# A change to a kernel

A Trainium2 kernel in raw Bass. Each change is traced through the code before it is run; then its result is given, and at the end why.

## The inputs

From the reference program:

~~~python
kernel_name = 'mk_recurrent_d2_jaxref_r8_1ba477'
~~~

The reference program's inputs, by name, type and shape:

~~~text
L0_attn_x: float32 [1, 2048, 256]
L0_attn_W_qkv: float32 [768, 256]
L0_attn_W_out: float32 [256, 256]
L0_ffn_weight: float32 [256, 256]
L0_ffn_bias: float32 [256]
L1_attn_qkv_w: float32 [768, 256]
L1_attn_qkv_b: float32 [768]
L1_attn_out_w: float32 [256, 256]
L1_attn_out_b: float32 [256]
L1_attn_alibi_slopes: float32 [16]
L1_ffn_gate_w: float32 [8, 256]
L1_ffn_gate_b: float32 [8]
L1_ffn_w1: float32 [8, 512, 256]
L1_ffn_b1: float32 [8, 512]
L1_ffn_w2: float32 [8, 256, 256]
L1_ffn_b2: float32 [8, 256]
~~~

## The kernel

This version passes the check below. Parts that the changes do not touch are left out, as marked.

~~~python
from contextlib import ExitStack
import concourse.bass as bass
from concourse import mybir
F32, F16, BF16, I32 = mybir.dt.float32, mybir.dt.float16, mybir.dt.bfloat16, mybir.dt.int32
ALU = mybir.AluOpType
ACT = mybir.ActivationFunctionType
AX = mybir.AxisListType
P = 128
S, D = 2048, 256
H, HD = 16, 16
KK = D // P
NT = S // P
CH = 512
NC = S // CH
TC = CH // P
E, I = 8, 256
WS = 16.0
# ... lines 18 to 35 left out
TOTAL = PAIRS * PER_PAIR
QUADS = 4
RING = 8
LEAD = 44
# ... lines 40 to 44 left out
def chunk_end(m):
    return PER_PAIR * (m // NC) + OFF[m % NC] + TILES[m % NC]
# ... lines 47 to 59 left out
TURN_AT = {chunk_end(m) - 1 + (17, 17, 11, 5)[m] if m < NC else chunk_end(m) - 1 + 5: m for m in range(NC * PAIRS)}
HEADS_AT = {chunk_end(m) - 1 + LEAD + 11: m for m in range(NC * PAIRS)}
# ... lines 62 to 65 left out
STEPS = TOTAL + LEAD
# ... lines 67 to 69 left out
ADD_AT = {TOTAL - 10 + 3 * n: t
          for n, t in enumerate([2 * q + r for q in END_PAIRS for r in range(2)])}
GATHERS = NT
GATHER_AT = {PER_PAIR * (PAIRS - 1) + 4 + 4 * n: n for n in range(NT)}
VALUES_AT = {PER_PAIR * p + LEAD + LAG + 3: p for p in range(1, PAIRS - 1)}
# ... lines 75 to 78 left out
def build(nc, x, w_qkv0, w_out0, w_ffn, b_ffn, w_qkv1, b_qk1, b_v1, w_out1, b_out1, slopes, pos_rows, pick,
          masks, ident, table, gate_w, gate_b, w1, b1, w2, b2, out):
    ctx = ExitStack()
    with ctx:
# ... lines 83 to 86 left out
        XO = sb("XO", [P, NT, D])
        ACC = sb("ACC", [P, NT, D])
# ... lines 89 to 92 left out
        VV = sb("VV", [P, NT, D])
# ... lines 94 to 97 left out
        VS = sb("VS", [P, 4, NT, HD + 1])
# ... lines 99 to 107 left out
        MV = sb("MV", [P, NT, 2])
        BST = sb("BST", [P, TC, 6])
        RSTD = sb("RSTD", [P, NT])
        VEPS = sb("VEPS", [P, NT])
        HALF = sb("HALF", [P, NT])
# ... lines 113 to 134 left out
        LG = sb("LG", [P, NT, E])
        TOP = sb("TOP", [P, 4, NT])
        WTS = sb("WTS", [P, 2, NT])
        HOT = sb("HOT", [P, E, NT], BF16)
        SLOT = sb("SLOT", [P, 2, NT], I32)
# ... lines 140 to 144 left out
        EX = ops32[:, 0:2048].rearrange("p (m n) -> p m n", m=4)
        RE = ops32[:, 2048:4096].rearrange("p (m n) -> p m n", m=4)
        PH = ops32[:, 4096:6144].rearrange("p (m n) -> p m n", m=4)
        KV = ops32[:, 6144:7168].rearrange("p (m n) -> p m n", m=2)
# ... lines 149 to 160 left out
        RT = u32[:, 0:512].rearrange("p (a t e) -> p a t e", a=4, t=NT)
# ... lines 162 to 167 left out
        TAB = pr32[:, S + D:S + D + E * NT + 8 + 24 + E * E]
# ... lines 169 to 203 left out
        x1_dram = nc.dram_tensor("x1_rows", (P, NT, D), F32, kind="Internal").ap()
        PS = [ctx.enter_context(nc.psum_tensor(f"bank{i}", [P, CH], F32)) for i in range(8)]
# ... lines 206 to 216 left out
        xth, xtl, proj, relus = (
            sem("xth"), sem("xtl"), sem("proj"), sem("relus"))
        phi_k, phi_q, scan_k, v_read, scan_kv = (
            sem("phi_k"), sem("phi_q"), sem("scan_k"), sem("v_read"), sem("scan_kv"))
        nd2, numden, rcp, outT = (
            sem("nd2"), sem("numden"), sem("rcp"), sem("outT"))
# ... lines 223 to 267 left out
        def wait(eng, semaphore, count):
            if not (isinstance(count, int) and count <= 0):
                eng.wait_ge(semaphore, count)
# ... lines 271 to 281 left out
        def _(sp):
# ... lines 283 to 328 left out
            sp.wait_ge(phi_q, 2 * NC)
            sp.wait_ge(scan_kv, 2 * NC)
            sp.wait_ge(numden, 2 * NC)
# ... lines 332 to 349 left out
            for h in range(4):
                sp.dma_start(OPS[ROWS_MAX, h, 1, :].rearrange("j (q t) -> j q t", q=NT),
                             UNITS[:, :].unsqueeze(1).broadcast_to([3, NT, P])).then_inc(ones_in, 16)
# ... lines 353 to 359 left out
            def fetch_block(b):
# ... lines 361 to 363 left out
                if b == 0:
                    sp.wait_ge(sorting, EXPERTS_KNOWN)
                    sp.wait_ge(x_scattered, 16 * 2 * NT)
                    sp.wait_ge(v_ps, NT)
# ... lines 368 to 380 left out
            for n in range(STEPS):
# ... lines 382 to 385 left out
                p, rest = divmod(n - LEAD - 1, PER_PAIR)
# ... lines 387 to 394 left out
            for n, pair in enumerate(END_PAIRS):
# ... lines 396 to 398 left out
            sp.wait_ge(out_st, 16 * (NT // 2))
        @block.gpsimd
        def _(pool):
# ... lines 402 to 420 left out
            def front(c):
                for m in range(2):
                    wait(pool, phi_q, 2 * c + m + 1)
                    wait(pool, scan_k, 2 * c + m + 1)
                    wait(pool, outT, 2 * c)
                    pool.tensor_tensor(DEN[:, m, :], PH[:, 2 + m, :], KC[:, m, :], ALU.mult).then_inc(nd2, 1)
                    wait(pool, scan_kv, 2 * c + m + 1)
                    pool.tensor_tensor(NUM[:, m, :], PH[:, 2 + m, :], KVC[:, m, :], ALU.mult).then_inc(numden, 1)
            def back(c):
                for r in range(2):
                    wait(pool, gate_mid, 2 * c + r + 1)
                    xs = XO[:, ds(TC * c + 2 * r, 2), :].rearrange("p t d -> p (t d)")
                    pool.tensor_tensor(xs, xs, GT[:, r, :], ALU.add).then_inc(x1_add, 1)
                if c:
                    rstd(NC + c, ds(TC * c - TC, TC))
            front(0)
            for c in range(NC - 1):
                front(c + 1)
                back(c)
            back(NC - 1)
            rstd(2 * NC, ds(TC * (NC - 1), TC))
            def head_values(h):
                pool.tensor_copy(VS[:, h % 4, :, 0:HD], VV[:, :, HD * h:HD * h + HD]).then_inc(vs_ready, 1)
            nought = NIL[:, 0:1].unsqueeze(1).broadcast_to([P, 2, TC])
            def maxima(m):
                par = m % 2
                pool.wait_ge(row_max, m + 1)
                pool.tensor_tensor(NP[:, par, :, 0, :], NM[:, par, :, :], nought, ALU.add).then_inc(max_part, 1)
                pool.wait_ge(max_part, 5 * m + 1)
                pool.tensor_tensor(NR[:, par, 0, :, :], NM[:, par, :, :], NP[:, par, :, 0, :], ALU.subtract).then_inc(max_part, 1)
                pool.wait_ge(max_part, 5 * m + 2)
                pool.tensor_tensor(NP[:, par, :, 1, :], NR[:, par, 0, :, :], nought, ALU.add).then_inc(max_part, 1)
                pool.wait_ge(max_part, 5 * m + 3)
                pool.tensor_tensor(NR[:, par, 1, :, :], NR[:, par, 0, :, :], NP[:, par, :, 1, :], ALU.subtract).then_inc(max_part, 1)
                pool.wait_ge(max_part, 5 * m + 4)
                pool.tensor_tensor(NP[:, par, :, 2, :], NR[:, par, 1, :, :], nought, ALU.add).then_inc(max_part, 1)
            pool.wait_ge(v_copied, NT)
            head_values(0)
            head_values(1)
            head_values(2)
            head_values(3)
            def scatter(tiles):
                for t in tiles:
                    pool.wait_ge(xr_low, t // 2 + 1)
                    for a in range(2):
                        pool.indirect_dma_start(
                            out=x_rows, out_offset=bass.IndirectOffsetOnAxis(ap=SLOT[:, a, t:t + 1], axis=0),
                            in_=XT[:, t % TC // 2, t % 2, CH * (t // TC):CH * (t // TC) + CH], in_offset=None).then_inc(x_scattered, 16)
            def gather(n):
                if n == 0:
                    for par in range(2):
                        pool.wait_ge(y_stored[par], 16 * ((BLOCKS + 1 - par) // 2))
                t = list(ADD_AT.values())[n]
                for a in range(2):
                    pool.indirect_dma_start(
                        out=GB[:, n, a, :], out_offset=None, in_=y_rows,
                        in_offset=bass.IndirectOffsetOnAxis(ap=SLOT[:, a, t:t + 1], axis=0)).then_inc(y_gathered[n], 16)
            pool.wait_ge(sorting, PLACED)
            pool.wait_ge(rows_zero, 16 * (SLOTS * BLOCKS // P // 2))
            scatter(range(0, 3))
# ... lines 481 to 488 stand in the diff
                if n in VALUES_AT:
                    p = VALUES_AT[n]
                    pool.wait_ge(pv_done, PER_PAIR // QUADS * p)
                    head_values(2 * p + 2)
                    head_values(2 * p + 3)
                if n in GATHER_AT:
                    gather(GATHER_AT[n])
            pool.wait_ge(x1_in, 16)
            for n, pair in enumerate(END_PAIRS):
                pool.wait_ge(fin_b, n + 1)
                xs = ops32[:, CH * pair:CH * pair + CH]
                pool.tensor_tensor(xs, xs, GT[:, n % 2, :], ALU.add).then_inc(fin_x, 1)
        @block.scalar
        def _(act):
            act.dma_start(STG[:, 0:1536], w_qkv0.rearrange("p k n -> p (k n)")).then_inc(w_in0, 16)
            act.dma_start(IDN[:, :], ident).then_inc(const_in, 16)
            for n, bias in enumerate((b_ffn, b_out1, b_v1, gate_b)):
                rows = slice(D // 8 * n, min(D // 8 * n + D // 8, BROWS))
                act.dma_start(BRW[rows, :], bias.rearrange("o (p n) -> (o p) n", n=8)).then_inc(brow_in, 16)
            act.dma_start(WF[:, :, :], w_ffn).then_inc(w_ffn_in, 16)
            act.dma_start(WO0[:, :, :], w_out0).then_inc(w_out_in, 16)
            act.dma_start(GW[:, :, :], gate_w).then_inc(small_in, 16)
            act.dma_start(BQK[:, :], b_qk1).then_inc(small_in, 16)
            act.dma_start(WO1[:, :, :], w_out1).then_inc(small_in, 16)
            act.dma_start(B1[:, :, :, :], b1).then_inc(small_in, 16)
            act.dma_start(SLB[:, :], slopes).then_inc(small_in, 16)
            act.dma_start(PICK[:, :, :], pick).then_inc(small_in, 16)
            act.wait_ge(w_in0, 16)
            act.activation(W0H[:, :, :].rearrange("p k n -> p (k n)"), STG[:, 0:1536], ACT.Copy, scale=WS).then_inc(w0h, 1)
            def high(c, k0):
                for k in range(KK):
# ... lines 520 to 526 stand in the diff
                    act.wait_ge(small_in, 16 * 6)
                    act.activation(WQH[:, :, 3 * D:], GW[:, :, :], ACT.Copy, scale=WS).then_inc(wq1h, 1)
# ... lines 529 to 535 stand in the diff
                    act.activation(EX[:, m, :], bank[:, :], ACT.Exp, scale=1 / WS)
                    act.activation(RE[:, m, :], bank[:, :], ACT.Relu, scale=1 / WS).then_inc(relus, 1)
            def back(c):
                for r in range(2):
                    wait(act, z_ps, 2 * c + r + 1)
                    if c:
                        wait(act, x1_add, 2 * c - 1 + r)
                    act.activation(GT[:, r, :], PS[6 + r][:, :], ACT.Silu).then_inc(z_read, 1)
            def first_reciprocal(c):
                if c == 0:
                    act.wait_ge(memset_done, 11)
                for m in range(2):
                    act.wait_ge(nd2, 2 * c + m + 1)
                    if c:
                        act.wait_ge(rcp, 4 * c - 2 + 2 * m)
                    act.activation(U[:, m, :], DEN[:, m, :], ACT.Ln, bias=TINY[:, 0:1]).then_inc(rcp_log, 1)
                for m in range(2):
                    act.wait_ge(rcp_log, 2 * c + m + 1)
                    act.activation(U[:, m, :], U[:, m, :], ACT.Exp, scale=-1.0).then_inc(rcp_first, 1)
            def position_rows(eight):
                act.wait_ge(scl, 6)
                act.wait_ge(cast_in, 32)
                for side in range(2):
                    wait(act, rows_kept[side], 16 * eight)
                    act.activation(PROWS[side], POSR[:, side, :], ACT.Copy, scale=SCL[:, side, eight:eight + 1])\
                        .then_inc(rows_made, 1)
            def high_parts(q):
                for e in (2 * q, 2 * q + 1):
                    act.wait_ge(last_in[e % 2] if e >= E - 2 else raw_in[e % 2], 16 if e >= E - 2 else 16 * q + 16)
                    act.activation(W1H[:, 1024 * e:1024 * e + 1024], raw_of(e), ACT.Copy, scale=WS).then_inc(w1h_done, 1)
            front(0)
# ... lines 567 to 578 stand in the diff
            act.wait_ge(scan_kv, 2 * NC)
            act.wait_ge(numden, 2 * NC)
            act.wait_ge(outT, 2 * NC)
            def values(c, tiles):
                for t in tiles:
                    tile = TC * c + t
                    bank = PS[6 + tile % 2]
                    act.wait_ge(v_ps, tile + 1)
                    act.activation(VV[:, tile, :], bank[:, 0:D], ACT.Copy, scale=1 / WS).then_inc(v_copied, 1)
                    act.activation(LG[:, tile, :], bank[:, D:D + E], ACT.Copy, scale=1 / WS).then_inc(lg_copied, 1)
            def part(m, j):
                scale = 1 / WS if m < 2 else SCORE * HD ** -0.5 / WS
                return act.activation(QP[m][:, j, :], PS[2 + m][:, :], ACT.Identity, scale=scale, bias=BQK[:, m:m + 1])
            def rows_high(c):
                act.wait_ge(v_ps, TC * c + TC)
                for r in range(2):
                    act.activation(XT[:, r, :, CH * c:CH * c + D], XN[:, TC * c + 2 * r:TC * c + 2 * r + 2, :],
                                   ACT.Copy).then_inc(xr_high, 1)
            act.wait_ge(gsplit, 1)
            for c in range(NC):
                if c == NC - 1:
                    values(c, range(TC))
                for m in range(4):
                    act.wait_ge(qk_ps, 4 * c + m + 1)
                    wait(act, parts_out[m], 16 * PART_DMAS * c)
                    if c == 0 and m == 0:
                        act.wait_ge(rows_kept[0], 32)
                        act.wait_ge(rows_kept[1], 32)
                    if c == 0 and m == 2:
                        act.wait_ge(x1_add, 2 * NC)
                    part(m, 0).then_inc(qk_p0, 1)
                if c + 1 < NC:
                    high(c + 1, KK * NC)
                if c:
                    rows_high(c - 1)
                for m in range(4):
                    act.wait_ge(qk_s1, 4 * c + m + 1)
                    part(m, 1).then_inc(qk_p1, 1)
                if c + 1 < NC:
                    values(c, range(TC))
                    if c == NC - 2:
                        act.wait_ge(w1l_done, E - 2)
                    high_parts(c + 1)
            rows_high(NC - 1)
            def gate_tanh(b, f):
# ... lines 624 to 629 left out
                act.activation(TH[:, b % 2, half], PS[5][:, 0:SLOTS], ACT.Tanh, scale=0.851 / WS,
# ... lines 631 to 648 left out
            def chunk_out(m):
                act.wait_ge(pv_done, chunk_end(m) // QUADS)
# ... lines 651 to 672 left out
            for n in range(STEPS):
                if n >= LEAD:
                    exponential(n - LEAD)
                    ended = ends_of(n - LEAD - LAG - 2) if n - LEAD >= LAG + 2 else None
# ... lines 677 to 690 left out
            for n in range(len(END_AT), NT // 2):
                end_out(n)
        @block.vector
        def _(dve):
            def norm_stats(c, k0):
# ... lines 696 to 702 left out
                dve.tensor_scalar(VEPS[:, ds(TC * c, TC)], MV[:, ds(TC * c, TC), 1:2].rearrange("p a d -> p (a d)"),
                                  LN_EPS, None, ALU.add).then_inc(var_eps, 1)
            def norm_apply(c, k0):
                dve.wait_ge(rstd_done, k0 + c + 1)
                if k0:
                    dve.wait_ge(xt_ps, KK * (c + 1))
                for t in range(TC):
                    dve.tensor_scalar(XN[:, TC * c + t, :],
                                      XO[:, ds(TC * c + t, 1), :].rearrange("p a d -> p (a d)"),
                                      MV[:, ds(TC * c + t, 1), 0:1].rearrange("p a d -> p (a d)"),
                                      RSTD[:, ds(TC * c + t, 1)], ALU.subtract, ALU.mult).then_inc(xn, 1)
            def low(c, k0):
                for k in range(KK):
                    wait(dve, xth, k0 + KK * c + k + 1)
                    dve.tensor_tensor(XTL[:, k, ds(CH * c, CH)], PS[k][:, :], XTH[:, k, ds(CH * c, CH)],
                                      ALU.subtract).then_inc(xtl, 1)
            def split_biases():
                dve.wait_ge(brow_in, 16 * 4)
                dve.tensor_scalar(BRW[D // 4:, :], BRW[D // 4:, :], WS, None, ALU.mult).then_inc(bias_part, 1)
# ... lines 722 to 727 left out
                dve.wait_ge(bias_part, 4)
                dve.tensor_tensor(BRR[:, 1, :], BRR[:, 0, :], BRP[:, 1, :], ALU.subtract).then_inc(bias_part, 1)
                dve.wait_ge(bias_part, 5)
                dve.tensor_copy(BRP[:, 2, :], BRR[:, 1, :]).then_inc(bias_part, 1)
            for c in range(NC):
                dve.wait_ge(x_in[c], 16)
                norm_stats(c, 0)
                if c == 0:
                    norm_apply(0, 0)
                    dve.wait_ge(w0h, 1)
                    dve.scalar_tensor_tensor(W0L[:, :, :].rearrange("p k n -> p (k n)"), STG[:, 0:1536], WS,
                                             W0H[:, :, :].rearrange("p k n -> p (k n)"),
                                             ALU.mult, ALU.subtract).then_inc(w0l, 1)
                    low(0, 0)
                    dve.wait_ge(w_ffn_in, 16)
                    dve.tensor_reduce(TOP[:, 0, 0:KK], WF[:, :, :], AX.X, ALU.add, apply_absolute_value=True)\
                        .then_inc(ffn_thr, 1)
                    dve.wait_ge(ffn_thr, 1)
                    dve.tensor_scalar(TOP[:, 1, 0:KK], TOP[:, 0, 0:KK], 1.0 / D, 0.7, ALU.mult, ALU.mult)\
                        .then_inc(ffn_thr, 1)
                    dve.wait_ge(ffn_thr, 2)
                    dve.tensor_scalar(TOP[:, 2, 0:KK], TOP[:, 1, 0:KK], -1.0, None, ALU.mult).then_inc(ffn_thr, 1)
                    dve.wait_ge(ffn_thr, 3)
                    for k in range(KK):
                        dve.tensor_scalar(NF[:, k, :], WF[:, k, :], TOP[:, 2, k:k + 1], None, ALU.is_lt).then_inc(ffn_q, 1)
                    dve.wait_ge(ffn_q, 2)
                    for k in range(KK):
                        dve.scalar_tensor_tensor(QF[:, k, :], WF[:, k, :], TOP[:, 1, k:k + 1], NF[:, k, :],
                                                 ALU.is_gt, ALU.subtract).then_inc(ffn_q, 1)
                    dve.wait_ge(ffn_q, 4)
                    dve.tensor_tensor(QF[:, :, :], QF[:, :, :], WF[:, :, :], ALU.subtract).then_inc(ffn_q, 1)
                    dve.wait_ge(ffn_q, 5)
                    dve.tensor_tensor(QF[:, :, :], WF[:, :, :], QF[:, :, :], ALU.add).then_inc(ffn_q, 1)
                    split_biases()
            dve.wait_ge(memset_done, 11)
            def ternary_low():
                for k in range(KK):
                    dve.wait_ge(ffn_h, k + 1)
                    dve.tensor_tensor(FL[:, k, :], PS[6 + k][:, 0:D], FH[:, k, :], ALU.subtract).then_inc(ffn_split, 1)
            def split_next_weights():
                dve.wait_ge(wq1h, 2)
                dve.scalar_tensor_tensor(WQL[:, :, 0:3 * D], STG3, WS, WQH[:, :, 0:3 * D], ALU.mult, ALU.subtract).then_inc(wq1l, 1)
                dve.wait_ge(small_in, 16 * 6)
# ... lines 771 to 782 stand in the diff
                if c == 2:
                    split_next_weights()
                for m in range(2):
                    wait(dve, relus, 4 * c + m + 1)
                    wait(dve, nd2, 2 * c)
                    dve.scalar_tensor_tensor(PH[:, m, :], EX[:, m, :], 1.0, RE[:, m, :], ALU.min, ALU.add)\
                        .then_inc(phi_k, 1)
                    wait(dve, phi_k, 2 * c + m + 1)
                    wait(dve, scan_k, 2 * c)
# ... lines 792 to 800 stand in the diff
                    wait(dve, scan_kv, 2 * c)
# ... lines 802 to 811 stand in the diff
                    dve.scalar_tensor_tensor(DEN[:, m, :], DEN[:, m, :], L0_EPS, U[:, m, :], ALU.add, ALU.mult).then_inc(rcp, 1)
                    dve.wait_ge(rcp, 4 * c + 2 * m + 1)
                    dve.scalar_tensor_tensor(DEN[:, m, :], DEN[:, m, :], 2.0, U[:, m, :], ALU.subtract, ALU.mult).then_inc(rcp, 1)
                    dve.wait_ge(rcp, 4 * c + 2 * m + 2)
                    wait(dve, numden, 2 * c + m + 1)
                    wait(dve, s_ps, 2 * c)
                    dve.scalar_tensor_tensor(OT0[:, m, :], NUM[:, m, :], -1.0, DEN[:, m, :], ALU.mult, ALU.mult).then_inc(outT, 1)
            def gated(c):
                for r in range(2):
                    wait(dve, z_read, 2 * c + r + 1)
                    wait(dve, s_ps, 2 * c + r + 1)
                    dve.scalar_tensor_tensor(GT[:, r, :], PS[6 + r][:, :], HD ** -0.5, GT[:, r, :], ALU.mult, ALU.mult)\
                        .then_inc(gate_mid, 1)
            def next_stats(c):
                wait(dve, x1_add, 2 * c + 2)
                norm_stats(c, NC)
            def prepare():
                dve.wait_ge(small_in, 16 * 6)
                dve.tensor_scalar(SLP[:, 0, :], SLB[:, :], UNIT, None, ALU.mult).then_inc(slope_part, 1)
                dve.wait_ge(slope_part, 1)
                dve.scalar_tensor_tensor(SLR[:, :], SLB[:, :], UNIT, SLP[:, 0, :], ALU.mult, ALU.subtract).then_inc(slope_part, 1)
                dve.wait_ge(slope_part, 2)
                dve.tensor_copy(SLP[:, 1, :], SLR[:, :]).then_inc(slope_part, 1)
                dve.wait_ge(slope_part, 3)
                dve.tensor_tensor(SLR[:, :], SLR[:, :], SLP[:, 1, :], ALU.subtract).then_inc(slope_part, 1)
                dve.wait_ge(slope_part, 4)
                dve.tensor_copy(SLP[:, 2, :], SLR[:, :]).then_inc(slope_part, 1)
                dve.wait_ge(slope_part, 5)
                for side in range(2):
                    dve.tensor_scalar(SCL[:, side, :], SLP[:, 0, :], PICK[:, side, 0:1], PICK[:, side, 3:4],
                                      ALU.mult, ALU.add).then_inc(scl, 1)
                for j in (1, 2):
                    for side in range(2):
# ... lines 845 to 860 stand in the diff
            def scale_biases():
                dve.tensor_scalar(B1S[:, :, 0, :], B1[:, :, 0, :], WS, None, ALU.mult).then_inc(b1_prep, 1)
                dve.tensor_scalar(B1S[:, :, 2, :], B1[:, :, 0, :], 0.851, None, ALU.mult).then_inc(b1_prep, 1)
                dve.tensor_scalar(B1S[:, :, 1, :], B1[:, :, 1, :], 1.0, WS, ALU.add, ALU.mult).then_inc(b1_prep, 1)
            RANK, TMP, FIRST, SECOND = RT[:, 0], RT[:, 1], RT[:, 2], RT[:, 3]
            def rank(c, k):
                tiles = slice(TC * c, TC * c + TC)
                own = LG[:, tiles, :].unsqueeze(3).broadcast_to([P, TC, E, E])
                other = LG[:, tiles, :].unsqueeze(2).broadcast_to([P, TC, E, E])
                lower = TAB[:, E * NT + 32:].rearrange("p (e f) -> p e f", e=E).unsqueeze(1).broadcast_to([P, TC, E, E])
                if c == 0 and k == 0:
                    dve.wait_ge(table_in, 16)
                if k == 0:
                    dve.wait_ge(lg_copied, TC * c + TC)
                wait(dve, ranked, 5 * c + k)
                if k == 0:
                    ins = dve.tensor_tensor(RIVAL, other, own, ALU.is_gt)
                elif k == 1:
                    ins = dve.tensor_tensor(EQUAL, other, own, ALU.is_equal)
                elif k == 2:
                    ins = dve.tensor_tensor(EQUAL, EQUAL, lower, ALU.mult)
                elif k == 3:
                    ins = dve.tensor_tensor(RIVAL, RIVAL, EQUAL, ALU.add)
                else:
                    ins = dve.tensor_reduce(RANK[:, tiles, :], RIVAL, AX.X, ALU.add)
                ins.then_inc(ranked, 1)
            def rows_low(c):
                for r in range(2):
                    dve.wait_ge(xr_high, 2 * c + r + 1)
                    dve.tensor_tensor(XT[:, r, :, CH * c + D:CH * c + 2 * D], XN[:, TC * c + 2 * r:TC * c + 2 * r + 2, :],
                                      XT[:, r, :, CH * c:CH * c + D], ALU.subtract).then_inc(xr_low, 1)
            def low_parts(q):
                for e in (2 * q, 2 * q + 1):
                    dve.wait_ge(w1h_done, e + 1)
                    dve.scalar_tensor_tensor(W1L[:, 1024 * e:1024 * e + 1024], raw_of(e), WS,
                                             W1H[:, 1024 * e:1024 * e + 1024], ALU.mult, ALU.subtract).then_inc(w1l_done, 1)
            norm_apply(1, NC)
            for c in range(NC):
                low_parts(c)
                if c + 1 < NC:
                    low(c + 1, KK * NC)
                if c + 2 < NC:
                    norm_apply(c + 2, NC)
                if c == 0:
                    scale_biases()
                elif c + 1 < NC:
# ... lines 907 to 912 left out
            def glu(b, f):
# ... lines 914 to 916 left out
                dve.scalar_tensor_tensor(GT[:, b % 2, half], TH[:, b % 2, half], 1.0, GT[:, b % 2, half],
                                         ALU.add, ALU.mult).then_inc(glu_done, 1)
            def linear(b, f):
                half = slice(SLOTS * f, SLOTS * f + SLOTS)
                dve.wait_ge(glu_done, 2 * b + f + 1)
                dve.scalar_tensor_tensor(YT[:, b % 2, f, 0:SLOTS], PS[5][:, SLOTS:2 * SLOTS], BB[:, b % 2, 1, f:f + 1],
                                         GT[:, b % 2, half], ALU.add, ALU.mult).then_inc(y_ready, 1)
            def expert_out(b):
                dve.wait_ge(ye_ps, b + 1)
                if b == 0:
                    dve.wait_ge(x_scattered, 16 * 2 * NT)
                if b >= 2:
                    dve.wait_ge(y_stored[b % 2], 16 * (b // 2))
                dve.scalar_tensor_tensor(YB[:, b % 2, :].rearrange("p (q d) -> p q d", d=D),
                                         B2B[:, b % 2:b % 2 + 1, :].broadcast_to([P, 2, D]), 2 * WS ** 2,
                                         PS[7][:, :].rearrange("p (q d) -> p q d", d=D), ALU.mult, ALU.add).then_inc(ye_copied, 1)
            def add_experts(n):
# ... lines 934 to 939 left out
                dve.scalar_tensor_tensor(ACC[:, t, :], GB[:, place, 1, :], WTS[:, 1, t:t + 1],
                                         ACC[:, t, :], ALU.mult, ALU.add).then_inc(y_added, 1)
# ... lines 942 to 944 left out
            STEP8, BLOCK24 = E * NT + 8, E * NT + 32
            found = FSLOT.rearrange("p a t -> p (a t)")[:, 0:24]
            def sort(k):
# ... lines 948 to 952 left out
                elif k == 1:
                    ins = dve.tensor_scalar(SECOND, RANK, 1.0, None, ALU.is_equal)
                elif k == 2:
                    ins = dve.tensor_tensor(HOT[:, :, :], FIRST.rearrange("p t e -> p e t"),
                                            SECOND.rearrange("p t e -> p e t"), ALU.add)
                elif k in (3, 5):
                    ins = dve.tensor_tensor(TMP, (FIRST, SECOND)[k // 2 - 1], LG[:, :, :], ALU.mult)
                elif k in (4, 6):
                    ins = dve.tensor_reduce(TOP[:, k // 2 - 2, :], TMP, AX.X, ALU.add)
                elif k == 7:
                    ins = dve.tensor_tensor(TOP[:, 2, :], TOP[:, 1, :], TOP[:, 0, :], ALU.subtract)
                elif k == 8:
                    dve.wait_ge(count_ps, 1)
                    ins = dve.tensor_tensor_scan(RUN, TAB[:, 0:E * NT], PS[6][:, P:2 * P], 0.0, ALU.mult, ALU.add)
                elif k == 9:
                    ins = dve.tensor_tensor(PLACE, RUN, PS[6][:, P:2 * P], ALU.subtract)
                elif k == 10:
                    ins = dve.tensor_tensor(over, run3[:, :, NT - 1:NT].broadcast_to([P, E, 8]),
                                            TAB[:, E * NT:STEP8].unsqueeze(1).broadcast_to([P, E, 8]), ALU.is_gt)
                elif k == 11:
                    ins = dve.tensor_reduce(NBLK, over, AX.X, ALU.add)
                elif k == 12:
                    ins = dve.tensor_tensor_scan(UPTO, ONES[:, 0:1].broadcast_to([P, E]), NBLK, 0.0, ALU.mult, ALU.add)
                elif k == 13:
                    ins = dve.tensor_tensor(BASE, UPTO, NBLK, ALU.subtract)
                elif k == 14:
                    ins = dve.tensor_tensor(PLACE, PLACE, PS[6][:, 0:P], ALU.add)
                elif k == 15:
                    ins = dve.scalar_tensor_tensor(place3, BASE.unsqueeze(2).broadcast_to([P, E, NT]), float(SLOTS), place3,
                                                   ALU.mult, ALU.add)
                elif k in (16, 18):
                    ins = dve.tensor_tensor(TMP, (FIRST, SECOND)[k // 2 - 8], place3.rearrange("p e t -> p t e"), ALU.mult)
                elif k in (17, 19):
                    ins = dve.tensor_reduce(FSLOT[:, k // 2 - 8, :], TMP, AX.X, ALU.add)
                elif k == 20:
                    ins = dve.tensor_copy(SLOT[:, :, :], FSLOT)
                elif k == 21:
                    ins = dve.tensor_tensor(FULL, UPTO.unsqueeze(1).broadcast_to([P, 24, E]),
                                            TAB[:, STEP8:BLOCK24].unsqueeze(2).broadcast_to([P, 24, E]), ALU.is_le)
                elif k == 22:
                    ins = dve.tensor_reduce(found, FULL, AX.X, ALU.add)
                elif k == 23:
                    ins = dve.tensor_scalar(EXPERT[:, :], found, float(E - 1), None, ALU.min)
                elif k == 24:
                    dve.wait_ge(expd, 1)
                    ins = dve.tensor_scalar(TOP[:, 0, :], TOP[:, 3, :], 1.0, None, ALU.add)
                elif k == 25:
                    ins = dve.reciprocal(TOP[:, 1, :], TOP[:, 0, :])
                elif k == 26:
                    ins = dve.tensor_tensor(TOP[:, 2, :], TOP[:, 3, :], TOP[:, 1, :], ALU.mult)
                else:
                    ins = dve.tensor_scalar(WTS[:, :, :], TOP[:, 1:3, :], 0.5 / WS ** 2, None, ALU.mult)
# ... lines 1005 to 1011 left out
            def row_maxima(m):
                a = ORDER[m % NC]
                dve.wait_ge(a_reduced, chunk_end(m))
# ... lines 1015 to 1019 left out
            def gather_groups(m):
                dve.wait_ge(o_ps, m + 1)
                dve.tensor_reduce(HS[:, m % 2], groups[:, :, :, 0:HD + 1, :], AX.X, ALU.add).then_inc(o_summed, 1)
# ... lines 1023 to 1032 left out
            def end_gate(n):
                dve.wait_ge(fin_th, n + 1)
                wait(dve, fin_x, n - 1)
                dve.scalar_tensor_tensor(GT[:, n % 2, :], TH[:, n % 2, :], 1.0,
                                         ACC[:, 2 * END_PAIRS[n]:2 * END_PAIRS[n] + 2, :].rearrange("p t d -> p (t d)"),
                                         ALU.add, ALU.mult).then_inc(fin_a, 1)
# ... lines 1039 to 1049 left out
            for n in range(STEPS):
# ... lines 1051 to 1062 left out
                if n - 1 in DOWN_AT:
                    expert_out(DOWN_AT[n - 1])
                if n in ADD_AT:
                    add_experts(n)
                if n - 1 in HEADS_AT:
                    m = HEADS_AT[n - 1]
                    if m == 0:
                        dve.wait_ge(x1_spill, 16 * NC)
                    gather_groups(m)
                    inverse(m)
                    divide(m)
                if n - 1 in END_AT:
                    end_gate(END_AT[n - 1])
                if n - 4 in END_AT:
                    end_product(END_AT[n - 4])
            gather_groups(NC * PAIRS - 1)
            inverse(NC * PAIRS - 1)
            divide(NC * PAIRS - 1)
            for n in range(len(END_AT), NT // 2):
                end_gate(n)
                end_product(n)
        @block.tensor
        def _(pe):
            mm = pe.matmul
            def transposes(c, k0):
                pe.wait_ge(xn, TC * (k0 + c) + TC)
                for k in range(KK):
                    for t in range(TC):
                        last = pe.transpose(PS[k][:, P * t:P * t + P],
                                            XN[:, TC * c + t, P * k:P * k + P],
                                            IDN[:, :])
                    last.then_inc(xt_ps, 1)
            def pairs(out, weight, data, weight_first, last=True, first=True):
                for k in range(KK):
                    for j, (wp, dp) in enumerate(((0, 0), (1, 0), (0, 1))):
                        w, d = weight[wp](k), data[dp](k)
                        done = mm(out, w if weight_first else d, d if weight_first else w,
                                  start=first and k == 0 and j == 0, stop=last and k == KK - 1 and j == 2)
                return done
            def x_cols(c):
                return [lambda k: XTH[:, k, ds(CH * c, CH)], lambda k: XTL[:, k, ds(CH * c, CH)]]
            def x_tile(c, t):
                return [lambda k: XTH[:, k, ds(CH * c + P * t, P)], lambda k: XTL[:, k, ds(CH * c + P * t, P)]]
# ... lines 1106 to 1116 stand in the diff
                    pairs(PS[2 + t % 4][:, :], [lambda k: W0H[:, k, cols], lambda k: W0L[:, k, cols]],
                          x_cols(c), True).then_inc(proj, 1)
            def back(c):
                for r in range(2):
                    if c:
                        wait(pe, gate_mid, 2 * c - 1 + r)
                    for q in range(2):
                        mm(PS[6 + r][:, D * q:D * q + D], ONEB[0:3, 0:P], BROW[:, 0:D], start=True, stop=False)
                        last = pairs(PS[6 + r][:, D * q:D * q + D], [lambda k: FH[:, k, :], lambda k: FL[:, k, :]],
                                     x_tile(c, 2 * r + q), False, first=False)
                    last.then_inc(z_ps, 1)
                if c + 2 < NC:
                    transposes(c + 2, 0)
                if c == NC - 1:
                    transposes(0, NC)
                for r in range(2):
                    wait(pe, z_read, 2 * c + r + 1)
                    wait(pe, outT, 2 * c + 2)
                    for q in range(2):
                        for k in range(KK):
                            last = mm(PS[6 + r][:, D * q:D * q + D], OT0[:, k, P * (2 * r + q):P * (2 * r + q) + P],
                                      WO0[:, k, :], start=k == 0, stop=k == KK - 1)
                    last.then_inc(s_ps, 1)
            pe.wait_ge(const_in, 16)
            transposes(0, 0)
            pe.wait_ge(w0l, 1)
            front(0)
            transposes(1, 0)
            pe.wait_ge(ffn_q, 6)
            for k in range(KK):
                for o in range(KK):
                    last = pe.transpose(PS[6 + k][:, P * o:P * o + P], QF[:, o, P * k:P * k + P], IDN[:, :])
                last.then_inc(ffn_t, 1)
            for c in range(NC - 1):
                front(c + 1)
                if c == 0:
                    pe.wait_ge(small_in, 16 * 6)
                    pe.wait_ge(ffn_split, 2)
                    pe.wait_ge(bias_in, 16)
                    pe.wait_ge(w_out_in, 16)
                    pe.wait_ge(memset_done, 11)
                back(c)
            back(NC - 1)
# ... lines 1160 to 1173 left out
            def count_tokens():
                pe.wait_ge(sorting, MARKED)
                pe.wait_ge(gate_mid, 2 * NC)
                pe.wait_ge(lg_copied, NT)
# ... lines 1178 to 1182 left out
            pe.wait_ge(relus, 4 * NC)
# ... lines 1184 to 1329 left out
            def scores(n):
                if n < TOTAL:
                    score_a(n)
                if n == LEAD:
                    pe.wait_ge(w1l_done, E)
                    pe.wait_ge(xr_low, NT // 2)
                if n >= LEAD:
                    score_b(n - LEAD)
                for half in range(2):
                    if n < TOTAL:
                        mask_a(n, half)
                    if n >= LEAD:
                        mask_b(n - LEAD, half)
            for n in range(STEPS):
# ... lines 1344 to 1346 left out
                if n >= LEAD:
                    tile = n - LEAD
                    if tile >= LAG and (tile - LAG) % QUADS == QUADS - 1:
                        values(tile - LAG - QUADS + 1)
                for use in [use for use in BANK7 if use[0] == n]:
# ... lines 1352 to 1356 left out
                    elif use[1] == 1:
# ... lines 1358 to 1372 left out
            for n in range(len(END_AT), NT // 2):
                end_turn(n)
            for n in range(len(END_AT), NT // 2):
# ... lines 1376 to 1379 left out
def _shape_constants():
# ... lines 1381 to 1386 left out
    masks = np.stack(halves + [np.eye(P),
                               np.where(q < k, 1.0, 0.0),
                               -np.eye(P) * WS,
                               -np.eye(P) * WS * HD ** 0.5 / SCORE], 1)
# ... lines 1391 to 1396 left out
    first = np.arange(E * NT) % NT == 0
# ... lines 1398 to 1430 left out
~~~

## The check

Each version is built for the chip and then run in the instruction-level simulator with its race detector on. The run must end, and the outputs must be finite and agree with the reference within bounds. A version can fail by a data race, a semaphore race, a deadlock, NaN or inf, wrong values, a read of memory that it has not written, or a refusal by the build. The simulator fills memory that was never written with NaN and refuses most reads of bytes that still belong to an earlier tile.

## Change 1, to the kernel above

~~~diff
--- before.py
+++ after.py
@@ -481,8 +481,10 @@
             maxima(0)
             scatter(range(3, 6))
             maxima(1)
-            scatter(range(6, NT))
-            for n in range(LEAD, STEPS):
+            scatter(range(6, 11))
+            maxima(2)
+            scatter(range(11, NT))
+            for n in range(chunk_end(2), STEPS):
                 ended = ends_of(n) if n < TOTAL else None
                 if ended is not None:
                     maxima(ended)
@@ -520,7 +522,8 @@
                     wait(act, xt_ps, k0 + KK * c + k + 1)
                     act.activation(XTH[:, k, ds(CH * c, CH)], PS[k][:, :], ACT.Copy).then_inc(xth, 1)
             def front(c):
-                high(c, 0)
+                if c == 0:
+                    high(0, 0)
                 if c == 2:
                     act.wait_ge(w_q1_in, 16)
                     act.activation(WQH[:, :, 0:3 * D], STG3, ACT.Copy, scale=WS).then_inc(wq1h, 1)
@@ -529,7 +532,7 @@
                     high_parts(0)
                 if c == 3:
                     position_rows(0)
-                for n, (m, t) in enumerate(((0, 0), (1, 1), (2, 4), (3, 5))):
+                for n, (m, t) in enumerate(((0, 0), (1, 1), (2, 2), (3, 3))):
                     wait(act, proj, 6 * c + t + 1)
                     wait(act, phi_k if m < 2 else phi_q, 2 * c)
                     bank = PS[2 + t % 4]
@@ -567,12 +570,15 @@
             for k in range(KK):
                 act.wait_ge(ffn_t, k + 1)
                 act.activation(FH[:, k, :], PS[6 + k][:, 0:D], ACT.Copy).then_inc(ffn_h, 1)
+            high(1, 0)
+            first_reciprocal(0)
             for c in range(NC - 1):
                 front(c + 1)
-                first_reciprocal(c)
                 back(c)
+                if c + 2 < NC:
+                    high(c + 2, 0)
+                first_reciprocal(c + 1)
             position_rows(1)
-            first_reciprocal(NC - 1)
             back(NC - 1)
             high(0, KK * NC)
             act.wait_ge(phi_q, 2 * NC)
@@ -771,12 +777,10 @@
                 dve.scalar_tensor_tensor(WQL[:, :, 3 * D:], GW[:, :, :], WS, WQH[:, :, 3 * D:], ALU.mult, ALU.subtract).then_inc(wq1l, 1)
                 dve.tensor_scalar(BQK[:, 2:4], BQK[:, 2:4], SCORE * HD ** -0.5, None, ALU.mult).then_inc(gsplit, 1)
             def front(c, more):
-                if c:
-                    low(c, 0)
+                if c >= 2:
+                    gated(c - 2)
                 if more:
                     norm_apply(c + 1, 0)
-                if c >= 2:
-                    gated(c - 2)
                 if c == 1:
                     ternary_low()
                     prepare()
@@ -792,9 +796,16 @@
                     dve.tensor_tensor_scan(KC[:, m, :], ONES[:, 0:1].broadcast_to([P, CH]), PH[:, m, :],
                                            KC[:, m, CH - 1:CH] if c else CAR[:, m, :], ALU.mult, ALU.add)\
                         .then_inc(scan_k, 1)
+                if more and c == 0:
+                    low(c + 1, 0)
                 for m in range(2):
-                    wait(dve, proj, 6 * c + 3 + m)
-                    dve.scalar_tensor_tensor(KV[:, m, :], PS[4 + m][:, :], 1 / WS, PH[:, m, :], ALU.mult, ALU.mult)\
+                    dve.wait_ge(relus, 4 * c + m + 3)
+                    wait(dve, numden, 2 * c)
+                    dve.scalar_tensor_tensor(PH[:, 2 + m, :], EX[:, 2 + m, :], 1.0, RE[:, 2 + m, :], ALU.min, ALU.add)\
+                        .then_inc(phi_q, 1)
+                for m in range(2):
+                    wait(dve, proj, 6 * c + 5 + m)
+                    dve.scalar_tensor_tensor(KV[:, m, :], PS[2 + m][:, :], 1 / WS, PH[:, m, :], ALU.mult, ALU.mult)\
                         .then_inc(v_read, 1)
                     wait(dve, v_read, 2 * c + m + 1)
                     wait(dve, numden, 2 * c)
@@ -802,10 +813,8 @@
                     dve.tensor_tensor_scan(KVC[:, m, :], ONES[:, 0:1].broadcast_to([P, CH]), KV[:, m, :],
                                            KVC[:, m, CH - 1:CH] if c else CAR[:, 2 + m, :], ALU.mult, ALU.add)\
                         .then_inc(scan_kv, 1)
-                for m in range(2):
-                    dve.wait_ge(relus, 4 * c + m + 3)
-                    dve.scalar_tensor_tensor(PH[:, 2 + m, :], EX[:, 2 + m, :], 1.0, RE[:, 2 + m, :], ALU.min, ALU.add)\
-                        .then_inc(phi_q, 1)
+                if more and c:
+                    low(c + 1, 0)
             def back(c):
                 for m in range(2):
                     dve.wait_ge(rcp_first, 2 * c + m + 1)
@@ -845,16 +854,14 @@
                         dve.wait_ge(scl, 2 * j)
                         dve.scalar_tensor_tensor(SCL[:, side, :], SLP[:, j, :], PICK[:, side, j:j + 1], SCL[:, side, :],
                                                  ALU.mult, ALU.add).then_inc(scl, 1)
-            front(0, True)
             for c in range(NC):
-                if c + 1 < NC:
-                    front(c + 1, c + 2 < NC)
-                if c == NC - 1:
-                    gated(c - 1)
-                    norm_apply(0, NC)
+                front(c, c + 1 < NC)
+                if c >= 2:
+                    next_stats(c - 2)
                 back(c)
-                if c:
-                    next_stats(c - 1)
+            norm_apply(0, NC)
+            gated(NC - 2)
+            next_stats(NC - 2)
             low(0, KK * NC)
             gated(NC - 1)
             next_stats(NC - 1)
@@ -1106,11 +1113,11 @@
             def front(c):
                 wait(pe, xth, KK * c + KK)
                 wait(pe, xtl, KK * c + KK)
-                for t, m in enumerate((2, 3, 4, 5, 0, 1)):
+                for t, m in enumerate((2, 3, 0, 1, 4, 5)):
                     if t < 2:
+                        wait(pe, v_read, 2 * c)
+                    elif t < 4:
                         wait(pe, relus, 4 * c)
-                    elif t < 4:
-                        wait(pe, v_read, 2 * c)
                     else:
                         wait(pe, relus, 4 * c + t - 3)
                     cols = slice(P * m, P * m + P)
~~~

### Trace

**Step 1. Hunks in order.**
- Pool tail: `maxima(2)` is placed between `scatter(range(6, 11))` and `scatter(range(11, NT))`, and the loop starts at `chunk_end(2)`. Touches NP, NR, row_max, max_part, x_scattered.
- ACT `front`: `high` is kept only for c == 0. Q tiles are now t = 2, 3.
- ACT driver: `high(1,0)` and `first_reciprocal(0)` come before the loop; `high(c+2,0)` and `first_reciprocal(c+1)` follow `back(c)`. Touches XTH, U, xth, rcp_log, rcp_first.
- DVE `front`: `gated` comes first, `low(c+1)` moves into the body, phi_q comes before KV, and KV reads PS[2+m].
- DVE driver: `next_stats(c-2)` sits between front and back, with a new tail.
- PE `front`: the order is K, Q, V, with new bank waits.

**Step 2. PE banks.** The order (2,3,0,1,4,5) with `PS[2 + t % 4]` puts K in banks 2, 3, Q in 4, 5 and V in 2, 3. ACT pairs EX rows 0, 1 with t = 0, 1 and rows 2, 3 with t = 2, 3, so K and Q match. V is at t = 4, 5, where proj is 6c+5 and 6c+6. DVE waits `6 * c + 5 + m` and reads `PS[2 + m]`, which agrees.

**Step 3. Can PE overwrite a bank still being read?** V at t = 4 waits relus 4c+1 and t = 5 waits 4c+2, which are the K evacuations of banks 2 and 3. K of the next chunk waits v_read 2c; for c = 1 that is 2, both V reads of chunk 0. Q waits relus 4c, the Q reads of the previous chunk. The later q/k stage writes banks 2..5. Its visible wait is relus 16, which no longer names the last reader of banks 2, 3. However, PE `back(3)` waits outT 8, and DVE issues those after its own `wait(dve, v_read, 2 * c + m + 1)` for chunk 3. The V reads have completed by then.

**Step 4. PH rows 2, 3 are now written before KV.** Pool reads them for DEN and NUM. The added `wait(dve, numden, 2 * c)` covers NUM, and the phi_k loop's `wait(dve, nd2, 2 * c)` covers DEN. KV reads PH rows 0, 1, already waited on through phi_k before the scan. KV's previous scan is covered by numden 2c, since NUM waited scan_kv. SP and ACT users of the finished operand area wait scan_kv 8 and numden 8 as well as phi_q 8, so an earlier phi_q releases nothing too soon.

**Step 5. Chunk 0 start: does a cycle form?** DVE `front(0)` applies norm 1, then phi_k and the scans, then `low(1,0)`, which waits xth 3, 4. ACT reaches `high(1,0)` after front(0) and the FH copies. The FH copies wait for ffn_t, which PE gives after front(0), `transposes(1,0)` (xn 8, already made) and ffn_q 6. PE front(0) needs only relus 1, 2. ACT front(0) needs proj 1..4. No edge returns to `low(1,0)`. Then phi_q 1, 2 follow, Pool front(0) gives nd2 1, 2, ACT `first_reciprocal(0)` runs and DVE back(0) completes outT 2.

**Step 6. Chunk 1.** DVE front(1) applies norm 2, does `ternary_low`, and at its end waits in `low(2,0)` for xth 5. ACT issues `high(2,0)` after front(1) and back(0). ACT back(0) needs z_ps 1, 2, which PE back(0) makes from ffn_split 2 with no gate wait. PE then runs `transposes(2,0)` on xn 12, before its z_read wait. So xt_ps 5, 6 arrive. Pool front(1) needs outT 2, phi_q and scan_kv, all already issued by DVE. `first_reciprocal(1)` follows with rcp 2, 4 from back(0).

**Step 7. Chunk 2.** DVE `gated(0)` needs z_read 2 and s_ps 2; PE back(0) gets outT 2. `split_next_weights` waits wq1h 2, made at the beginning of ACT front(2), whose predecessor `first_reciprocal(1)` was cleared. `low(3,0)` needs ACT `high(3,0)` after ACT back(1). That needs x1_add 1, 2 from Pool back(0), fed by gated(0), and z_ps 3, 4 with gate_mid 1, 2. PE then transposes chunk 3 on xn 16. `next_stats(0)` waits x1_add 2. Pool front(2) comes after back(0) and needs outT 4 from DVE back(1).

**Step 8. Chunk 3 and tail.** gated(1) feeds Pool back(1); its rstd concerns chunk 0, whose stats DVE issued before back(2). Pool front(3) then needs outT 6, from DVE back(2). `next_stats(1)` needs x1_add 4. ACT `first_reciprocal(3)` gets nd2 7, 8. `norm_apply(0, NC)` needs rstd_done 5, from Pool back(1). gated(2) gives gate_mid 6, so Pool back(2) and PE back(3) advance; next_stats(2) needs x1_add 6. PE `transposes(0, NC)` has xn 20. ACT back(3) needs x1_add 5, 6 and then `high(0, 8)` lets `low(0, 8)` end. gated(3) needs s_ps 8, with outT 8 issued before. No cycle.

**Step 9. Are PS[0], PS[1] safe with the moved `high`?** `transposes(c+2)` follows PE front(c+1), which waits xth and xtl for chunk c+1, so both readers are finished. `low` waits xth before reading the same bank as ACT, which keeps two engines out of one bank. The Trainium skill makes same-bank concurrent reads a collision, so this wait matters. U is guarded by `rcp, 4 * c - 2 + 2 * m`, the second product of the previous chunk's same m.

**Step 10. Stats and GT.** `next_stats` still runs in the order 0..3, so var_eps counts keep their meaning. MV for chunk 0 was read by norm_apply(0, 0) long before. Silu into GT still waits x1_add of the chunk before.

**Step 11. Pool tail.** row_max 3 depends on a_reduced `chunk_end(2)`. Does anything before that need all scatters? `fetch_block(0)` on SP and `expert_out(0)` on DVE wait 16·2·16. Where they stand among the steps is left out, as is `ends_of`. The former loop from LEAD = 44 handled m = 2 after explicit 0 and 1; starting at `chunk_end(2)` fits an end at `chunk_end(2) - 1`, taken now by the explicit call. The max_part counts run on as 5m+1. VALUES_AT and GATHER_AT keys begin beyond PER_PAIR, so none is skipped.

**Step 12. Weighing.** The riskiest new access is V in banks 2, 3, closed by `wait(pe, v_read, 2 * c)` and, at the end, by outT 8. The four-engine order has no cycle on the printed lines. The remaining doubt is the earlier `maxima(2)` against unseen SP and DVE lines, which would show as a hang. The forecast is a pass.

Verdict before the run: it passes the check (chance of passing: 81 in 100).

### Result

The version passed the check. It also gave the right result on a Trainium2 chip.

## Why change 1 passed

A near version deadlocked:

~~~text
DeadlockException: Deadlock detected!
simulate(): machine quiescent with 23 timeline(s) still parked — deadlock:
  core 0 I-1220: parked on SemWait { wait: SyncWait { sync_type: semaphore, id: 143, ant_name: Some("gate_mid"), wait_mode: sem_ge_imm, wait_value: Some(1), wait_reg: None }, receive_overhead_ns: 35 }
  core 0 I-1907: parked on SemWait { wait: SyncWait { sync_type: semaphore, id: 139, ant_name: Some("z_ps"), wait_mode: sem_ge_imm, wait_value: Some(1), wait_reg: None }, receive_overhead_ns: 8 }
[cut]
~~~

From that version to this one:

~~~diff
--- before.py
+++ after.py
@@ -782,4 +782,7 @@
                 if more:
                     norm_apply(c + 1, 0)
+                if c == 1:
+                    ternary_low()
+                    prepare()
                 if c == 2:
                     split_next_weights()
@@ -813,7 +816,4 @@
                 if more and c:
                     low(c + 1, 0)
-                if c == 1:
-                    ternary_low()
-                    prepare()
             def back(c):
                 for m in range(2):
~~~

The easiest place to break was DVE `front(1)`. ACT issues `high(2, 0)` after `back(0)`, and `back(0)` waits z_ps 1. PE `back(0)` makes z_ps only after `pe.wait_ge(ffn_split, 2)`, and DVE raises ffn_split in `ternary_low()`. DVE `low(2, 0)` waits xth 5 from that `high(2, 0)`. So `ternary_low()` must stand before `low(c + 1, 0)` at c == 1, as it does under `if c == 1:` near the top of `front`.

The near version puts `ternary_low()` after `if more and c: low(c + 1, 0)`. The cycle is then DVE on xth, ACT on z_ps, PE on ffn_split, and back to DVE. The message prints z_ps at value 1, which fits ACT `back(0)`, and gate_mid at value 1, likely Pool `back(0)`, starved because `gated(0)` comes later on DVE. The DVE and PE waits are not among the printed lines, so their part is read from the code.

The rule comes from the code: each engine issues its waits in program order, so an increment behind a blocked wait never arrives. In the kernel before the change, ACT's `high(2, 0)` in `front(2)` also came after `back(0)`, but DVE's `low(2, 0)` stood at the start of its `front(2)`, after the `ternary_low()` of `front(1)`, so `low` did not hang on z_ps.

The trace in hindsight. The forecast was right. Step 6 decided it: it places `ternary_low` before the `low(2,0)` wait for xth 5, and takes z_ps 1, 2 from ffn_split 2, the very edge that the near version closes into a cycle.

One false step: step 5, "PE front(0) needs only relus 1, 2". It also waits xth 2 and xtl 2; both are supplied by `high(0, 0)` and `low(0, 0)` before this point, so the conclusion stands.

Step 11 rested on left-out lines: the SP and DVE step positions, `ends_of`, and the values behind `chunk_end(2)`. The pass settles its doubt about a hang from the earlier `maxima(2)`.

To carry over. When a producer stands behind another stage on one in-order engine and the wait for it is moved earlier, check on the consuming engine that nothing this stage needs is issued after the wait for that producer.
